# Reworked semaphore waits on the GpSimd and Vector queues of the fused two-layer graph-attention kernel

A Trainium2 kernel in raw Bass, reviewed for correctness before it was run.

## The reference

~~~python
import numpy as np
import jax
import jax.numpy as jnp
def _softmax(x, axis=-1):
    return jax.nn.softmax(x, axis=axis)
def _gelu(x):
    return jax.nn.gelu(x, approximate=True)
def _silu(x):
    return jax.nn.silu(x)
def _sigmoid(x):
    return jax.nn.sigmoid(x)
def _layernorm(x, axis=-1, eps=1e-05):
    m = jnp.mean(x, axis=axis, keepdims=True)
    v = jnp.var(x, axis=axis, keepdims=True)
    return (x - m) / jnp.sqrt(v + eps)
def _scatter_add(tgt, idx, src, axis=0):
    return tgt.at[idx].add(src)
def _segment_sum(src, seg, n):
    return jax.ops.segment_sum(src, seg, n)
kernel_name = 'mk_adj_seq_d2_adj_r2_a96eb5'
def setup_inputs(seed: int=0):
    np.random.seed(seed)
    _w = jnp.asarray
    def _rec_inputs():
        import jax
        import jax.numpy as jnp
        _gk = jax.random.key(seed)
        x = 7.22e-05 + 1 * jax.random.normal(jax.random.fold_in(_gk, 1), (128, 128, 256), jnp.float32)
        _a = jax.random.bernoulli(jax.random.fold_in(_gk, 2), 0.125, (128, 128, 128))
        _a = jnp.logical_or(_a, jnp.eye(128, dtype=bool))
        _af = _a.astype(jnp.float32)
        adj = _af
        return (x, adj)
    x, adj = _rec_inputs()
    def _L0_gnn_setup():
        import jax, jax.numpy as jnp
        import numpy as np
        BS, N, H = (8, 1024, 256)
        NEG_INF = -1000000000.0
        LEAKY_SLOPE = 0.01
        key = jax.random.key(seed)
        ks = jax.random.split(key, 8)
        feats = jax.random.normal(ks[0], (BS, N, H), dtype=jnp.float32)
        adj = jax.random.randint(ks[1], (BS, N, N), 0, 2).astype(jnp.float32)
        adj = jnp.maximum(adj, jnp.eye(N, dtype=jnp.float32)[None])
        s = 1.0 / np.sqrt(H)
        return {'feats': feats, 'adj_mat': adj, 'fc_w': jax.random.normal(ks[2], (H, H), dtype=jnp.float32) * s, 'fc_b': jax.random.normal(ks[3], (H,), dtype=jnp.float32) * s, 'q_w': jax.random.normal(ks[4], (1, H), dtype=jnp.float32) * s, 'q_b': jax.random.normal(ks[5], (1,), dtype=jnp.float32) * s, 'k_w': jax.random.normal(ks[6], (1, H), dtype=jnp.float32) * s, 'k_b': jax.random.normal(ks[7], (1,), dtype=jnp.float32) * s}
    _L0_gnn_all = _L0_gnn_setup()
    _L0_gnn_in = {k: v for k, v in _L0_gnn_all.items() if k in ('fc_w', 'fc_b', 'q_w', 'q_b', 'k_w', 'k_b')}
    del _L0_gnn_all
    def _L1_gnn_setup():
        import jax, jax.numpy as jnp
        import numpy as np
        B, N, D, H = (8, 512, 256, 8)
        DK = D // H
        LN_EPS = 1e-05
        ADJ_MIN = 1e-08
        def _layer_norm(x, gamma, beta):
            mu = jnp.mean(x, axis=-1, keepdims=True)
            var = jnp.mean(jnp.square(x - mu), axis=-1, keepdims=True)
            return (x - mu) * jax.lax.rsqrt(var + LN_EPS) * gamma + beta
        key = jax.random.key(seed)
        ks = jax.random.split(key, 12)
        x = jax.random.normal(ks[0], (B, N, D), dtype=jnp.float32)
        adj = jax.random.uniform(ks[1], (B, N, N), dtype=jnp.float32)
        adj = adj / jnp.sum(adj, axis=-1, keepdims=True)
        s = 1.0 / np.sqrt(D)
        Wq = jax.random.normal(ks[2], (D, D), dtype=jnp.float32) * s
        bq = jnp.zeros((D,), dtype=jnp.float32)
        Wk = jax.random.normal(ks[3], (D, D), dtype=jnp.float32) * s
        bk = jnp.zeros((D,), dtype=jnp.float32)
        Wv = jax.random.normal(ks[4], (D, D), dtype=jnp.float32) * s
        bv = jnp.zeros((D,), dtype=jnp.float32)
        Wo = jax.random.normal(ks[5], (D, D), dtype=jnp.float32) * s
        bo = jnp.zeros((D,), dtype=jnp.float32)
        gamma = jnp.ones((D,), dtype=jnp.float32)
        beta = jnp.zeros((D,), dtype=jnp.float32)
        return {'x': x, 'adj': adj, 'Wq': Wq, 'bq': bq, 'Wk': Wk, 'bk': bk, 'Wv': Wv, 'bv': bv, 'Wo': Wo, 'bo': bo, 'gamma': gamma, 'beta': beta}
    _L1_gnn_all = _L1_gnn_setup()
    _L1_gnn_in = {k: v for k, v in _L1_gnn_all.items() if k in ('Wq', 'bq', 'Wk', 'bk', 'Wv', 'bv', 'Wo', 'bo', 'gamma', 'beta')}
    del _L1_gnn_all
    return {'x': x, 'adj': adj, 'L0_gnn_fc_w': _L0_gnn_in['fc_w'], 'L0_gnn_fc_b': _L0_gnn_in['fc_b'], 'L0_gnn_q_w': _L0_gnn_in['q_w'], 'L0_gnn_q_b': _L0_gnn_in['q_b'], 'L0_gnn_k_w': _L0_gnn_in['k_w'], 'L0_gnn_k_b': _L0_gnn_in['k_b'], 'L1_gnn_Wq': _L1_gnn_in['Wq'], 'L1_gnn_bq': _L1_gnn_in['bq'], 'L1_gnn_Wk': _L1_gnn_in['Wk'], 'L1_gnn_bk': _L1_gnn_in['bk'], 'L1_gnn_Wv': _L1_gnn_in['Wv'], 'L1_gnn_bv': _L1_gnn_in['bv'], 'L1_gnn_Wo': _L1_gnn_in['Wo'], 'L1_gnn_bo': _L1_gnn_in['bo'], 'L1_gnn_gamma': _L1_gnn_in['gamma'], 'L1_gnn_beta': _L1_gnn_in['beta']}
def reference(x, adj, L0_gnn_fc_w, L0_gnn_fc_b, L0_gnn_q_w, L0_gnn_q_b, L0_gnn_k_w, L0_gnn_k_b, L1_gnn_Wq, L1_gnn_bq, L1_gnn_Wk, L1_gnn_bk, L1_gnn_Wv, L1_gnn_bv, L1_gnn_Wo, L1_gnn_bo, L1_gnn_gamma, L1_gnn_beta):
    import jax
    import jax.numpy as jnp
    def _L0_gnn_ref(feats, adj_mat, fc_w, fc_b, q_w, q_b, k_w, k_b):
        import jax, jax.numpy as jnp
        import numpy as np
        BS, N, H = (8, 1024, 256)
        NEG_INF = -1000000000.0
        LEAKY_SLOPE = 0.01
        feat_proj = jnp.einsum('bnh,oh->bno', feats, fc_w) + fc_b
        q = jnp.einsum('bnh,oh->bno', feat_proj, q_w) + q_b
        k = jnp.einsum('bnh,oh->bno', feat_proj, k_w) + k_b
        logits = q + jnp.swapaxes(k, 2, 1)
        masked = logits + (1.0 - adj_mat) * NEG_INF
        masked = jnp.where(masked >= 0, masked, LEAKY_SLOPE * masked)
        atten = jax.nn.softmax(masked, axis=-1)
        out = jnp.einsum('bnm,bmh->bnh', atten, feat_proj)
        return out + feats
    def _L1_gnn_ref(x, adj, Wq, bq, Wk, bk, Wv, bv, Wo, bo, gamma, beta):
        import jax, jax.numpy as jnp
        import numpy as np
        B, N, D, H = (8, 512, 256, 8)
        DK = D // H
        LN_EPS = 1e-05
        ADJ_MIN = 1e-08
        def _layer_norm(x, gamma, beta):
            mu = jnp.mean(x, axis=-1, keepdims=True)
            var = jnp.mean(jnp.square(x - mu), axis=-1, keepdims=True)
            return (x - mu) * jax.lax.rsqrt(var + LN_EPS) * gamma + beta
        b, n, d = x.shape
        q = (x @ Wq.T + bq).reshape(b, n, H, DK).transpose(0, 2, 1, 3)
        k = (x @ Wk.T + bk).reshape(b, n, H, DK).transpose(0, 2, 1, 3)
        v = (x @ Wv.T + bv).reshape(b, n, H, DK).transpose(0, 2, 1, 3)
        logits = jnp.einsum('bhqd,bhkd->bhqk', q, k) / np.sqrt(DK)
        logits = logits + jnp.log(jnp.clip(adj, ADJ_MIN, None))[:, None, :, :]
        attn = jax.nn.softmax(logits, axis=-1)
        out = jnp.einsum('bhqk,bhkd->bhqd', attn, v)
        out = out.transpose(0, 2, 1, 3).reshape(b, n, d)
        out = out @ Wo.T + bo
        return _layer_norm(x + out, gamma, beta)
    x = _L0_gnn_ref(x, adj, L0_gnn_fc_w, L0_gnn_fc_b, L0_gnn_q_w, L0_gnn_q_b, L0_gnn_k_w, L0_gnn_k_b)
    x = _L1_gnn_ref(x, adj, L1_gnn_Wq, L1_gnn_bq, L1_gnn_Wk, L1_gnn_bk, L1_gnn_Wv, L1_gnn_bv, L1_gnn_Wo, L1_gnn_bo, L1_gnn_gamma, L1_gnn_beta)
    return x
_drawn_inputs = setup_inputs
def setup_inputs(seed=0):
    import zlib
    import numpy as np
    out = dict(_drawn_inputs(seed))
    spreads = {'L1_gnn_bq': (0.0, 0.274),
     'L1_gnn_bk': (0.0, 0.8),
     'L1_gnn_bv': (0.0, 0.1),
     'L1_gnn_bo': (0.0, 0.1),
     'L1_gnn_gamma': (1.0, 0.2),
     'L1_gnn_beta': (0.0, 0.1)}
    factors = {}
    for name, (base, spread) in spreads.items():
        noise = np.random.default_rng([zlib.crc32(name.encode()), seed]).standard_normal(out[name].shape)
        drawn = base * np.exp(spread * noise) if base else spread * noise
        out[name] = jnp.asarray(drawn.astype(out[name].dtype))
    for name, factor in factors.items():
        out[name] = (out[name] * factor).astype(out[name].dtype)
    return out
~~~

## The kernel before

This version failed with a data race:

~~~text
RaceCondition: Single-core race (core 0)
READ(adj_clip) without proper synchronization with prior op WRITE(adj_clip) which is Pool instruction #11, but this READ is only synchronized with Pool instructions through #10.
Prior Instruction I-1656 :  PL TensorScalarPtr out=[dt.float32@adj_clip_set:[[512, 128], [1, 512]]] in=[dt.float32@adj_in_set:[[512, 128], [1, 512]], 0.00000001] op0=AluOpType.max reverse0=False op1=AluOpType.bypass reverse1=False apply_transpose=False is_tensor_scalar_addr=False is_scalar_tensor_tensor=False is_tensor_tensor_scan=False negate_second_output=False  update:S[clip_ready]++1
Current Instruction I-1658 :  PL TensorTensor wait:S[exp_ready0]>=1 out=[dt.float32@probs_set:[[2048, 128], [1, 512]]] in=[dt.float32@probs_set:[[2048, 128], [1, 512]], dt.float32@adj_clip_set:[[512, 128], [0, 4], [1, 128]]] op=AluOpType.mult  update:S[masked_ready0]++1
~~~

~~~python
from contextlib import ExitStack
import concourse.bass as bass
from concourse import mybir
B, N, D = 128, 128, 256
H = 8
DK = D // H
P = 128
C = D // P
HC = H // C
G = 4
T = B // G
NEG = -1.0e9
SLOPE = 0.01
CLIP = 1e-8
EPS = 1e-5
SCALE = float(DK) ** -0.5
F32 = mybir.dt.float32
ALU = mybir.AluOpType
ACT = mybir.ActivationFunctionType
AX_X = mybir.AxisListType.X
FRONT0 = ["V01", "fp1", "fp3", "V23", "AV01", "x1T01", "Q0", "K0"]
FRONT1 = ["fp0", "fp2", "kb", "ET", "AV23", "x1T23", "Q1", "K1"]
NEXT0 = [n for n in FRONT0 if n[0] != "V"]
OWN0 = [n for n in FRONT0 if n[0] == "V"]
def gat_then_attention(nc, x, xT, adj, fc_w, fc_wT, fc_b, q_w, q_b, k_w, k_b,
                       WqT, bq, WkT, bk, WvT, bv, WoT, bo, gamma, beta, out):
    with ExitStack() as ctx:
        def sb(name, *shape):
            return ctx.enter_context(nc.sbuf_tensor(name, [P, *shape], F32))
        def bank(name):
            return ctx.enter_context(nc.psum_tensor(name, [P, 512], F32))
        def sem(name):
            return ctx.enter_context(nc.semaphore(name))
        ident = sb("ident", P)
        ones = sb("ones", P)
        halves = sb("halves", 1)
        fcw_nat = sb("fcw_nat", C, D)
        fcw = sb("fcw", C, D + 2)
        qk_w = sb("qk_w", C, 2)
        fcb_col = sb("fcb_col", C)
        qkb = sb("qkb", 2)
        fcb = sb("fcb", D + 2)
        wq, wk, wv, wo = (sb(n, C, D) for n in ("wq", "wk", "wv", "wo"))
        bq_col, bk_col, bv_col = (sb(n, C) for n in ("bq_col", "bk_col", "bv_col"))
        bq_scaled = sb("bq_scaled", C)
        bo_row, gamma_row, beta_row = (sb(n, D) for n in ("bo_row", "gamma_row", "beta_row"))
        x_in = sb("x_in", G, D)
        xT_in = sb("xT_in", G, C, N)
        adj_in = sb("adj_in", G, N)
        mask = sb("mask", G, N)
        fp = sb("fp", G, D + 2)
        logit = sb("logit", G, N)
        leaky = sb("leaky", G, N)
        neg_max0 = sb("neg_max0", G)
        neg_leaky_max = sb("neg_leaky_max", G)
        exp0 = sb("exp0", G, N)
        sum0 = sb("sum0", G)
        rinv0 = sb("rinv0", G)
        exp0T = sb("exp0T", G, N)
        x1 = sb("x1", G, D)
        x1T = sb("x1T", G, C, N)
        resid = sb("resid", G, D)
        adj_clip = sb("adj_clip", G, N)
        QT = sb("QT", C, G, N)
        KT = sb("KT", C, G, HC, N)
        V = sb("V", G, D)
        neg_max = sb("neg_max", H)
        probs = sb("probs", 2, H, N)
        sums = sb("sums", H)
        rinv = sb("rinv", H)
        probsT = sb("probsT", H, N)
        OT = sb("OT", C, N)
        y = sb("y", D)
        stats = sb("stats", 6)
        mean_var = sb("mean_var", 2)
        var_eps = sb("var_eps", 1)
        rstd = sb("rstd", 1)
        centred = sb("centred", D)
        out_sb = sb("out_sb", G, D)
        s_ps = [bank("s_ps0"), bank("s_ps1")]
        pt_ps = [bank("pt_ps0"), bank("pt_ps1")]
        f_ps = [bank("f_ps0"), bank("f_ps1")]
        ot_ps = bank("ot_ps")
        y_ps = bank("y_ps")
        weights_loaded = sem("weights_loaded")
        ident_step = sem("ident_step")
        consts_ready = sem("consts_ready")
        kt_zeroed = sem("kt_zeroed")
        fold_filled = sem("fold_filled")
        fold_copied = sem("fold_copied")
        bias_step = sem("bias_step")
        bq_ready = sem("bq_ready")
        x_loaded, xT_loaded, adj_loaded = sem("x_loaded"), sem("xT_loaded"), sem("adj_loaded")
        f_filled = [sem("f_filled0"), sem("f_filled1")]
        f_drained = [sem("f_drained0"), sem("f_drained1")]
        mask_ready = sem("mask_ready")
        leaky_ready = sem("leaky_ready")
        max0_ready = sem("max0_ready")
        neg_leaky_ready = sem("neg_leaky_ready")
        exp0_ready = sem("exp0_ready")
        rinv0_ready = sem("rinv0_ready")
        resid_ready = sem("resid_ready")
        clip_ready = sem("clip_ready")
        s_filled = [sem("s_filled0"), sem("s_filled1")]
        max_ready = [sem("max_ready0"), sem("max_ready1")]
        exp_ready = [sem("exp_ready0"), sem("exp_ready1")]
        masked_ready = [sem("masked_ready0"), sem("masked_ready1")]
        sum_ready = [sem("sum_ready0"), sem("sum_ready1")]
        rinv_ready = [sem("rinv_ready0"), sem("rinv_ready1")]
        probs_ready = [sem("probs_ready0"), sem("probs_ready1")]
        pt_filled = [sem("pt_filled0"), sem("pt_filled1")]
        pt_copied = [sem("pt_copied0"), sem("pt_copied1")]
        ot_filled, ot_copied = sem("ot_filled"), sem("ot_copied")
        y_filled, y_ready = sem("y_filled"), sem("y_ready")
        stats_ready, var_ready = sem("stats_ready"), sem("var_ready")
        eps_added, rstd_ready = sem("eps_added"), sem("rstd_ready")
        centred_ready, out_ready = sem("centred_ready"), sem("out_ready")
        out_stored = [sem(f"out_stored{s}") for s in range(G)]
        x_g = x.rearrange("(t g) n d -> t n g d", g=G)
        xT_g = xT.rearrange("(t g) (c p) n -> t p g c n", g=G, p=P)
        adj_g = adj.rearrange("(t g) n m -> t n g m", g=G)
        out_g = out.rearrange("(t g) n d -> t g n d", g=G)
        def at_least(eng, semaphore, value):
            if not (isinstance(value, int) and value <= 0):
                eng.wait_ge(semaphore, value)
        def wait_apart(eng, semaphore, value):
            eng.wait_ge(semaphore, value)
            eng.wait_ge(weights_loaded, 16 * len(WEIGHTS))
        def use0(name, t, front, attn):
            order = FRONT0 if front and attn else NEXT0 if front else OWN0
            return (0 if isinstance(t, int) and t < 0 else len(NEXT0) + len(FRONT0) * t) + order.index(name)
        def use1(name, t):
            return len(FRONT1) * (t + 1) + FRONT1.index(name)
        def over_groups(eng, iteration):
            iteration(-1, True, False)
            iteration(0, True, True)
            with eng.Fori(1, T - 1) as t:
                iteration(t, True, True)
            iteration(T - 1, False, True)
        WEIGHTS = [
            (fcw_nat[:, :, :], fc_w.rearrange("(c p) n -> p c n", p=P)),
            (fcw[:, :, 0:D], fc_wT.rearrange("(c p) n -> p c n", p=P)),
            (wq[:, :, :], WqT.rearrange("(c p) n -> p c n", p=P)),
            (wk[:, :, :], WkT.rearrange("(c p) n -> p c n", p=P)),
            (wv[:, :, :], WvT.rearrange("(c p) n -> p c n", p=P)),
            (wo[:, :, :], WoT.rearrange("(c p) n -> p c n", p=P)),
            (qk_w[:, :, 0], q_w.rearrange("a (c p) -> p (a c)", p=P)),
            (qk_w[:, :, 1], k_w.rearrange("a (c p) -> p (a c)", p=P)),
            (fcb_col[:, :], fc_b.rearrange("(c p) -> p c", p=P)),
            (bq_col[:, :], bq.rearrange("(c p) -> p c", p=P)),
            (bk_col[:, :], bk.rearrange("(c p) -> p c", p=P)),
            (bv_col[:, :], bv.rearrange("(c p) -> p c", p=P)),
            (fcb[:, 0:D], fc_b.partition_broadcast(P)),
            (bo_row[:, :], bo.partition_broadcast(P)),
            (gamma_row[:, :], gamma.partition_broadcast(P)),
            (beta_row[:, :], beta.partition_broadcast(P)),
            (qkb[:, 0:1], q_b.partition_broadcast(P)),
            (qkb[:, 1:2], k_b.partition_broadcast(P)),
        ]
        block = ctx.enter_context(nc.Block())
        @block.sync
        def _(sp):
            for dst, src in WEIGHTS:
                sp.dma_start(dst, src, allow_slow_non_contiguous=True).then_inc(weights_loaded, 16)
            def load_xT(u):
                if isinstance(u, int) and u == 1:
                    sp.wait_ge(f_filled[0], NEXT0.index("fp3") + 1)
                elif not isinstance(u, int) or u > 1:
                    sp.wait_ge(f_filled[0], use0("fp3", u - 2, True, True) + 1)
                sp.dma_start(xT_in[:, :, :, :], xT_g[u]).then_inc(xT_loaded, 16)
            def load_x(u):
                if not (isinstance(u, int) and u == 0):
                    sp.wait_ge(f_drained[1], use1("AV23", u - 2) + 1)
                sp.dma_start(x_in[:, :, :], x_g[u]).then_inc(x_loaded, 16)
            def load_adj(u):
                at_least(sp, clip_ready, u)
                sp.dma_start(adj_in[:, :, :], adj_g[u]).then_inc(adj_loaded, 16)
            def store(t, s):
                sp.wait_ge(out_ready, G * t + s + 1)
                sp.dma_start(out_g[t, s], out_sb[:, s, :]).then_inc(out_stored[s], 16)
            def iteration(t, load, attn):
                if load:
                    load_xT(t + 2)
                if attn:
                    store(t, 0)
                if load:
                    load_x(t + 2)
                if attn:
                    store(t, 1)
                    store(t, 2)
                if load:
                    load_adj(t + 2)
                if attn:
                    store(t, 3)
            load_xT(0)
            load_x(0)
            load_adj(0)
            iteration(-1, True, False)
            iteration(0, True, True)
            with sp.Fori(1, T - 2) as t:
                iteration(t, True, True)
            iteration(T - 2, False, True)
            iteration(T - 1, False, True)
            for s in range(G):
                sp.wait_ge(out_stored[s], 16 * T)
        @block.tensor
        def _(pe):
            mm, tr = nc.tensor.matmul, nc.tensor.transpose
            pe.wait_ge(weights_loaded, 16 * len(WEIGHTS))
            pe.wait_ge(consts_ready, 1)
            for c in range(C):
                for o in range(C):
                    mm(y_ps[:, 2 * c:2 * c + 2], fcw_nat[:, o, c * P:(c + 1) * P], qk_w[:, o, :],
                       start=(o == 0), stop=(o == C - 1))
            for o in range(C):
                last = mm(y_ps[:, 4:6], fcb_col[:, o:o + 1].to_broadcast([P, P]), qk_w[:, o, :],
                          start=(o == 0), stop=(o == C - 1))
            last.then_inc(fold_filled, 1)
            pe.wait_ge(fold_copied, 2)
            def iteration(t, front, attn):
                u = t + 1
                def fill0(name):
                    n = use0(name, t, front, attn)
                    at_least(pe, f_drained[0], n)
                    return n
                def fill1(name):
                    n = use1(name, t)
                    at_least(pe, f_drained[1], n)
                    return n
                def projected(g):
                    b = 1 - g % 2
                    (fill1 if b else fill0)(f"fp{g}")
                    for c in range(C):
                        last = mm(f_ps[b][:, 0:D + 2], xT_in[:, g, c, :], fcw[:, c, :],
                                  start=(c == 0), stop=(c == C - 1))
                    last.then_inc(f_filled[b], 1)
                def values(name, g0):
                    fill0(name)
                    for g in (g0, g0 + 1):
                        for c in range(C):
                            last = mm(f_ps[0][:, (g - g0) * D:(g - g0 + 1) * D], x1T[:, g, c, :], wv[:, c, :],
                                      start=(c == 0), stop=(c == C - 1))
                    last.then_inc(f_filled[0], 1)
                def scores(s):
                    n = G * t + s
                    for h2 in range(C):
                        at_least(pe, exp_ready[h2], n)
                        mm(s_ps[h2][:, :], QT[:, h2, s, :], KT[:, h2, s, :, :],
                           start=True, stop=True).then_inc(s_filled[h2], 1)
                def transpose_probs(s):
                    n = G * t + s
                    for h2 in range(C):
                        at_least(pe, pt_copied[h2], n)
                        pe.wait_ge(probs_ready[h2], n + 1)
                        for h in range(HC):
                            last = tr(pt_ps[h2][:, h * N:(h + 1) * N], probs[:, s % 2, h2 * HC + h, :], ident[:, :])
                        last.then_inc(pt_filled[h2], 1)
                def attend(s):
                    n = G * t + s
                    at_least(pe, ot_copied, n)
                    if s == 0:
                        pe.wait_ge(f_drained[0], use0("V01", t, front, attn) + 1)
                    if s == 2:
                        pe.wait_ge(f_drained[0], use0("V23", t, front, attn) + 1)
                    for h2 in range(C):
                        pe.wait_ge(pt_copied[h2], n + 1)
                        for h in range(HC):
                            f0 = (h2 * HC + h) * DK
                            last = mm(ot_ps[h * DK:(h + 1) * DK, h2 * N:(h2 + 1) * N], V[:, s, f0:f0 + DK],
                                      probsT[:, h2 * HC + h, :], start=True, stop=True)
                    last.then_inc(ot_filled, 1)
                def project_out(s):
                    n = G * t + s
                    at_least(pe, y_ready, n)
                    pe.wait_ge(ot_copied, n + 1)
                    for c in range(C):
                        last = mm(y_ps[:, 0:D], OT[:, c, :], wo[:, c, :], start=(c == 0), stop=(c == C - 1))
                    last.then_inc(y_filled, 1)
                def aggregate(g0):
                    b = g0 // 2
                    (fill1 if b else fill0)("AV23" if b else "AV01")
                    for g in (g0, g0 + 1):
                        last = mm(f_ps[b][:, (g - g0) * D:(g - g0 + 1) * D], exp0T[:, g, :], fp[:, g, 0:D],
                                  start=True, stop=True)
                    last.then_inc(f_filled[b], 1)
                def transpose_x1(g0):
                    b = g0 // 2
                    (fill1 if b else fill0)("x1T23" if b else "x1T01")
                    for g in (g0, g0 + 1):
                        for c in range(C):
                            last = tr(f_ps[b][:, ((g - g0) * C + c) * N:((g - g0) * C + c + 1) * N],
                                      x1[:, g, c * P:(c + 1) * P], ident[:, :])
                    last.then_inc(f_filled[b], 1)
                def project(name, w, o):
                    (fill1 if o else fill0)(name)
                    for c in range(C):
                        last = mm(f_ps[o][:, :], w[:, c, o * P:(o + 1) * P], x1T[:, :, c, :],
                                  start=(c == 0), stop=(c == C - 1))
                    last.then_inc(f_filled[o], 1)
                if attn:
                    pe.wait_ge(f_drained[0], (len(NEXT0) + len(FRONT0) * t))
                    pe.wait_ge(f_drained[1], len(FRONT1) * (t + 1))
                    scores(0)
                    values("V01", 0)
                if front:
                    pe.wait_ge(xT_loaded, 16 * (u + 1))
                    for g in range(G):
                        projected(g)
                if attn:
                    scores(1)
                    transpose_probs(0)
                if front:
                    fill1("kb")
                    pe.wait_ge(f_drained[0], use0("fp3", t, front, attn) + 1)
                    for g in range(G):
                        last = mm(f_ps[1][:, g * N:(g + 1) * N], fp[:, g, D + 1:D + 2].to_broadcast([P, P]),
                                  ident[:, :], start=True, stop=True)
                    last.then_inc(f_filled[1], 1)
                if attn:
                    values("V23", 2)
                    attend(0)
                    project_out(0)
                    scores(2)
                    transpose_probs(1)
                if front:
                    fill1("ET")
                    for g in range(G):
                        pe.wait_ge(exp0_ready, G * u + g + 1)
                        last = tr(f_ps[1][:, g * N:(g + 1) * N], exp0[:, g, :], ident[:, :])
                    last.then_inc(f_filled[1], 1)
                    pe.wait_ge(f_drained[1], use1("ET", t) + 1)
                    aggregate(0)
                if attn:
                    attend(1)
                if front:
                    aggregate(2)
                if attn:
                    project_out(1)
                if front:
                    transpose_x1(0)
                    transpose_x1(2)
                if attn:
                    scores(3)
                    transpose_probs(2)
                if front:
                    pe.wait_ge(f_drained[0], use0("x1T01", t, front, attn) + 1)
                    pe.wait_ge(f_drained[1], use1("x1T23", t) + 1)
                    project("Q0", wq, 0)
                if attn:
                    attend(2)
                if front:
                    project("Q1", wq, 1)
                if attn:
                    project_out(2)
                if front:
                    project("K0", wk, 0)
                if attn:
                    transpose_probs(3)
                if front:
                    project("K1", wk, 1)
                if attn:
                    attend(3)
                    project_out(3)
            over_groups(pe, iteration)
        @block.scalar
        def _(act):
            fn = nc.scalar.activation
            def iteration(t, front, attn):
                u = t + 1
                def exp_half(s, h2):
                    act.wait_ge(max_ready[h2], G * t + s + 1)
                    for h in range(HC):
                        last = fn(probs[:, s % 2, h2 * HC + h, :], s_ps[h2][:, h * N:(h + 1) * N], ACT.Exp,
                                  bias=neg_max[:, h2 * HC + h:h2 * HC + h + 1])
                    last.then_inc(exp_ready[h2], 1)
                def copy_pt(s):
                    act.wait_ge(pt_filled[0], G * t + s + 1)
                    fn(probsT[:, 0:HC, :], pt_ps[0][:, :], ACT.Copy).then_inc(pt_copied[0], 1)
                def copy_ot(s):
                    act.wait_ge(ot_filled, G * t + s + 1)
                    for c in range(C):
                        last = fn(OT[:, c, :], ot_ps[:, c * N:(c + 1) * N], ACT.Identity, bias=bv_col[:, c:c + 1])
                    last.then_inc(ot_copied, 1)
                def copy_v(name, g0):
                    act.wait_ge(f_filled[0], use0(name, t, front, attn) + 1)
                    fn(V[:, g0:g0 + 2, :], f_ps[0][:, :], ACT.Copy).then_inc(f_drained[0], 1)
                def copy_q(o):
                    act.wait_ge(f_filled[o], (use1("Q1", t) if o else use0("Q0", t, front, attn)) + 1)
                    fn(QT[:, o, :, :], f_ps[o][:, :], ACT.Identity, bias=bq_scaled[:, o:o + 1],
                       scale=SCALE).then_inc(f_drained[o], 1)
                def copy_k(o):
                    act.wait_ge(f_filled[o], (use1("K1", t) if o else use0("K0", t, front, attn)) + 1)
                    for h in range(HC):
                        q = slice(h * DK, (h + 1) * DK)
                        last = fn(KT[q, o, :, h, :], f_ps[o][q, :], ACT.Identity, bias=bk_col[q, o:o + 1])
                    last.then_inc(f_drained[o], 1)
                if attn:
                    exp_half(0, 0)
                    exp_half(0, 1)
                    copy_v("V01", 0)
                    exp_half(1, 0)
                    copy_pt(0)
                    exp_half(1, 1)
                    copy_v("V23", 2)
                    copy_ot(0)
                if front:
                    act.wait_ge(leaky_ready, u + 1)
                    act.wait_ge(neg_leaky_ready, u + 1)
                    for g in range(G):
                        fn(exp0[:, g, :], leaky[:, g, :], ACT.Exp, bias=neg_leaky_max[:, g:g + 1],
                           accum_out=sum0[:, g:g + 1]).then_inc(exp0_ready, 1)
                if attn:
                    exp_half(2, 0)
                    copy_pt(1)
                    exp_half(2, 1)
                if front:
                    act.wait_ge(f_filled[1], use1("ET", t) + 1)
                    fn(exp0T[:, :, :], f_ps[1][:, :], ACT.Copy).then_inc(f_drained[1], 1)
                if attn:
                    copy_ot(1)
                if front:
                    act.wait_ge(f_filled[0], use0("x1T01", t, front, attn) + 1)
                    fn(x1T[:, 0:2, :, :], f_ps[0][:, :], ACT.Copy).then_inc(f_drained[0], 1)
                    act.wait_ge(f_filled[1], use1("x1T23", t) + 1)
                    fn(x1T[:, 2:4, :, :], f_ps[1][:, :], ACT.Copy).then_inc(f_drained[1], 1)
                if attn:
                    exp_half(3, 0)
                    copy_pt(2)
                    exp_half(3, 1)
                if front:
                    copy_q(0)
                if attn:
                    copy_ot(2)
                if front:
                    copy_q(1)
                    copy_k(0)
                if attn:
                    copy_pt(3)
                if front:
                    copy_k(1)
                if attn:
                    copy_ot(3)
            act.wait_ge(weights_loaded, 16 * len(WEIGHTS))
            fn(bq_scaled[:, :], bq_col[:, :], ACT.Copy, scale=SCALE).then_inc(bq_ready, 1)
            act.wait_ge(bq_ready, 1)
            act.wait_ge(kt_zeroed, 1)
            over_groups(act, iteration)
        @block.vector
        def _(dve):
            v = nc.vector
            def iteration(t, front, attn):
                u = t + 1
                def row_max(s):
                    for h2 in range(C):
                        dve.wait_ge(s_filled[h2], G * t + s + 1)
                        v.tensor_reduce(neg_max[:, h2 * HC:(h2 + 1) * HC],
                                        s_ps[h2][:, :].rearrange("p (h n) -> p h n", h=HC), AX_X, ALU.max,
                                        negate=True).then_inc(max_ready[h2], 1)
                def row_sum(s, h2):
                    n = G * t + s
                    hs = slice(h2 * HC, (h2 + 1) * HC)
                    dve.wait_ge(masked_ready[h2], n + 1)
                    v.tensor_reduce(sums[:, hs], probs[:, s % 2, hs, :], AX_X, ALU.add).then_inc(sum_ready[h2], 1)
                    dve.wait_ge(sum_ready[h2], n + 1)
                    v.reciprocal(rinv[:, hs], sums[:, hs]).then_inc(rinv_ready[h2], 1)
                def copy_pt(s):
                    dve.wait_ge(pt_filled[1], G * t + s + 1)
                    v.tensor_copy(probsT[:, HC:H, :],
                                  pt_ps[1][:, :].rearrange("p (h n) -> p h n", h=HC)).then_inc(pt_copied[1], 1)
                def project_drain(g):
                    b = 1 - g % 2
                    name = f"fp{g}"
                    dve.wait_ge(f_filled[b], (use1(name, t) if b else use0(name, t, front, attn)) + 1)
                    v.tensor_tensor(fp[:, g, :], f_ps[b][:, 0:D + 2], fcb[:, :], ALU.add).then_inc(f_drained[b], 1)
                def add_residual(s):
                    n = G * t + s
                    dve.wait_ge(y_filled, n + 1)
                    if s == 0:
                        dve.wait_ge(resid_ready, t + 1)
                    v.tensor_tensor(y[:, :], y_ps[:, 0:D], resid[:, s, :], ALU.add).then_inc(y_ready, 1)
                    dve.wait_ge(y_ready, n + 1)
                    v.bn_stats(stats[:, :], y[:, :]).then_inc(stats_ready, 1)
                    at_least(dve, rstd_ready, n)
                    wait_apart(dve, stats_ready, n + 1)
                    v.bn_aggr(mean_var[:, :], stats[:, :]).then_inc(var_ready, 1)
                def normalise(s):
                    n = G * t + s
                    dve.wait_ge(var_ready, n + 1)
                    v.scalar_tensor_tensor(centred[:, :], y[:, :], mean_var[:, 0:1], gamma_row[:, :],
                                           ALU.subtract, ALU.mult).then_inc(centred_ready, 1)
                    dve.wait_ge(centred_ready, n + 1)
                    dve.wait_ge(rstd_ready, n + 1)
                    at_least(dve, out_stored[s], 16 * t)
                    v.scalar_tensor_tensor(out_sb[:, s, :], centred[:, :], rstd[:, 0:1], beta_row[:, :],
                                           ALU.mult, ALU.add).then_inc(out_ready, 1)
                def first_layer(g0):
                    b = g0 // 2
                    dve.wait_ge(f_filled[b], (use1("AV23", t) if b else use0("AV01", t, front, attn)) + 1)
                    if g0 == 0:
                        dve.wait_ge(rinv0_ready, u + 1)
                        at_least(dve, resid_ready, u)
                        dve.wait_ge(x_loaded, 16 * (u + 1))
                    for g in (g0, g0 + 1):
                        last = v.scalar_tensor_tensor(x1[:, g, :], f_ps[b][:, (g - g0) * D:(g - g0 + 1) * D],
                                                      rinv0[:, g:g + 1], x_in[:, g, :], ALU.mult, ALU.add)
                    last.then_inc(f_drained[b], 1)
                if attn:
                    row_max(0)
                    row_sum(0, 0)
                if front:
                    project_drain(0)
                if attn:
                    row_sum(0, 1)
                if front:
                    for g in range(1, G):
                        project_drain(g)
                if attn:
                    row_max(1)
                    copy_pt(0)
                    row_sum(1, 0)
                if front:
                    dve.wait_ge(f_filled[1], use1("kb", t) + 1)
                    dve.wait_ge(mask_ready, u + 1)
                    dve.wait_ge(f_drained[0], use0("fp3", t, front, attn) + 1)
                    dve.wait_ge(f_drained[1], use1("fp2", t) + 1)
                    for g in range(G):
                        last = v.scalar_tensor_tensor(logit[:, g, :], f_ps[1][:, g * N:(g + 1) * N],
                                                      fp[:, g, D:D + 1], mask[:, g, :], ALU.add, ALU.add)
                    last.then_inc(f_drained[1], 1)
                    dve.wait_ge(f_drained[1], use1("kb", t) + 1)
                    v.tensor_reduce(neg_max0[:, :], logit[:, :, :], AX_X, ALU.max, negate=True).then_inc(max0_ready, 1)
                    v.scalar_tensor_tensor(leaky[:, :, :], logit[:, :, :], SLOPE, logit[:, :, :],
                                           ALU.mult, ALU.max).then_inc(leaky_ready, 1)
                    dve.wait_ge(max0_ready, u + 1)
                    v.scalar_tensor_tensor(neg_leaky_max[:, :], neg_max0[:, :], SLOPE, neg_max0[:, :],
                                           ALU.mult, ALU.min).then_inc(neg_leaky_ready, 1)
                if attn:
                    row_sum(1, 1)
                    add_residual(0)
                    normalise(0)
                    row_max(2)
                    copy_pt(1)
                    row_sum(2, 0)
                if front:
                    dve.wait_ge(exp0_ready, G * (u + 1))
                    v.reciprocal(rinv0[:, :], sum0[:, :]).then_inc(rinv0_ready, 1)
                    first_layer(0)
                if attn:
                    row_sum(2, 1)
                if front:
                    first_layer(2)
                if attn:
                    add_residual(1)
                    normalise(1)
                    row_max(3)
                    copy_pt(2)
                    row_sum(3, 0)
                    row_sum(3, 1)
                    add_residual(2)
                    normalise(2)
                    copy_pt(3)
                    add_residual(3)
                    normalise(3)
            v.memset(KT[:, :, :, :, :], 0.0).then_inc(kt_zeroed, 1)
            dve.wait_ge(weights_loaded, 16 * len(WEIGHTS))
            dve.wait_ge(fold_filled, 1)
            v.tensor_copy(fcw[:, :, D:D + 2],
                          y_ps[:, 0:4].rearrange("p (c w) -> p c w", c=C)).then_inc(fold_copied, 1)
            v.tensor_tensor(fcb[:, D:D + 2], y_ps[:, 4:6], qkb[:, :], ALU.add).then_inc(fold_copied, 1)
            dve.wait_ge(fold_copied, 2)
            over_groups(dve, iteration)
        @block.gpsimd
        def _(pool):
            g_ = nc.gpsimd
            def iteration(t, front, attn):
                u = t + 1
                def mask_probs(s):
                    for h2 in range(C):
                        hs = slice(h2 * HC, (h2 + 1) * HC)
                        pool.wait_ge(exp_ready[h2], G * t + s + 1)
                        g_.tensor_tensor(probs[:, s % 2, hs, :], probs[:, s % 2, hs, :],
                                         adj_clip[:, s:s + 1, :].to_broadcast([P, HC, N]),
                                         ALU.mult).then_inc(masked_ready[h2], 1)
                def scale_probs(s):
                    for h2 in range(C):
                        hs = slice(h2 * HC, (h2 + 1) * HC)
                        pool.wait_ge(rinv_ready[h2], G * t + s + 1)
                        g_.tensor_tensor(probs[:, s % 2, hs, :], probs[:, s % 2, hs, :],
                                         rinv[:, hs].unsqueeze(2).to_broadcast([P, HC, N]),
                                         ALU.mult).then_inc(probs_ready[h2], 1)
                def inverse_deviation(s):
                    n = G * t + s
                    wait_apart(pool, var_ready, n + 1)
                    g_.tensor_scalar(var_eps[:, :], mean_var[:, 1:2], EPS, None, ALU.add).then_inc(eps_added, 1)
                    pool.wait_ge(eps_added, n + 1)
                    at_least(pool, out_ready, n)
                    g_.tensor_tensor(rstd[:, :], var_eps[:, :], halves[:, :], ALU.pow).then_inc(rstd_ready, 1)
                if attn:
                    mask_probs(0)
                    scale_probs(0)
                    g_.tensor_tensor(resid[:, :, :], x1[:, :, :],
                                     bo_row[:, :].unsqueeze(1).to_broadcast([P, G, D]),
                                     ALU.add).then_inc(resid_ready, 1)
                if front:
                    if not (isinstance(u, int) and u == 0):
                        pool.wait_ge(f_drained[1], use1("kb", t - 1) + 1)
                    wait_apart(pool, adj_loaded, 16 * (u + 1))
                    g_.tensor_scalar(mask[:, :, :], adj_in[:, :, :], 1.0, -NEG, ALU.subtract,
                                     ALU.mult).then_inc(mask_ready, 1)
                if attn:
                    mask_probs(1)
                    scale_probs(1)
                    inverse_deviation(0)
                    mask_probs(2)
                    scale_probs(2)
                    inverse_deviation(1)
                    mask_probs(3)
                    scale_probs(3)
                    inverse_deviation(2)
                    inverse_deviation(3)
                if front:
                    g_.tensor_scalar(adj_clip[:, :, :], adj_in[:, :, :], CLIP, None, ALU.max).then_inc(clip_ready, 1)
            g_.memset(ident[:, :], 0.0).then_inc(ident_step, 1)
            g_.memset(ones[:, :], 1.0)
            g_.memset(halves[:, :], -0.5).then_inc(ident_step, 1)
            pool.wait_ge(ident_step, 2)
            g_.affine_select(out=ident[:, :], in_=ident[:, :], compare_op=ALU.not_equal, fill=1.0, base=0,
                             pattern=[[-1, P]], channel_multiplier=1).then_inc(consts_ready, 1)
            pool.wait_ge(consts_ready, 1)
            pool.wait_ge(weights_loaded, 16 * len(WEIGHTS))
            over_groups(pool, iteration)
_INS = ["x", "xT", "adj", "fc_w", "fc_wT", "fc_b", "q_w", "q_b", "k_w", "k_b",
        "WqT", "bq", "WkT", "bk", "WvT", "bv", "WoT", "bo", "gamma", "beta"]
def kernel(x, adj, L0_gnn_fc_w, L0_gnn_fc_b, L0_gnn_q_w, L0_gnn_q_b, L0_gnn_k_w, L0_gnn_k_b,
           L1_gnn_Wq, L1_gnn_bq, L1_gnn_Wk, L1_gnn_bk, L1_gnn_Wv, L1_gnn_bv, L1_gnn_Wo, L1_gnn_bo,
           L1_gnn_gamma, L1_gnn_beta):
    import numpy as np
    import concourse.bacc as bacc
    from concourse.bass_utils import run_bass_kernel_spmd
    given = dict(
        x=x, xT=np.transpose(np.asarray(x), (0, 2, 1)), adj=adj,
        fc_w=L0_gnn_fc_w, fc_wT=np.asarray(L0_gnn_fc_w).T, fc_b=L0_gnn_fc_b,
        q_w=L0_gnn_q_w, q_b=L0_gnn_q_b, k_w=L0_gnn_k_w, k_b=L0_gnn_k_b,
        WqT=np.asarray(L1_gnn_Wq).T, bq=L1_gnn_bq, WkT=np.asarray(L1_gnn_Wk).T, bk=L1_gnn_bk,
        WvT=np.asarray(L1_gnn_Wv).T, bv=L1_gnn_bv, WoT=np.asarray(L1_gnn_Wo).T, bo=L1_gnn_bo,
        gamma=L1_gnn_gamma, beta=L1_gnn_beta,
    )
    nc = bacc.Bacc("TRN2", target_bir_lowering=False, num_devices=1)
    arrays, args = {}, []
    for name in _INS:
        a = np.ascontiguousarray(given[name])
        arrays[f"in_{name}"] = a
        args.append(nc.dram_tensor(f"in_{name}", a.shape, mybir.dt.from_np(a.dtype), kind="ExternalInput").ap())
    out = nc.dram_tensor("out", (B, N, D), F32, kind="ExternalOutput").ap()
    gat_then_attention(nc, *args, out)
    r = run_bass_kernel_spmd(nc, [arrays], core_ids=[0])
    return r.results[0]["out"]
~~~

## The change

The change orders GpSimd's reads of the clipped adjacency tile behind the GpSimd instruction that wrote it for the same group. It also regroups waits: the adjacency-load wait and the mask-reuse wait move ahead of the residual add. The wait on the just-computed value now comes before or after its companion wait in a different order. The arithmetic, the tiles and the software pipeline over 32 groups stay as they were.

~~~diff
--- before.py
+++ after.py
@@ -123,10 +123,10 @@
         def at_least(eng, semaphore, value):
             if not (isinstance(value, int) and value <= 0):
                 eng.wait_ge(semaphore, value)
         def wait_apart(eng, semaphore, value):
+            eng.wait_ge(weights_loaded, 16 * len(WEIGHTS))
             eng.wait_ge(semaphore, value)
-            eng.wait_ge(weights_loaded, 16 * len(WEIGHTS))
         def use0(name, t, front, attn):
             order = FRONT0 if front and attn else NEXT0 if front else OWN0
             return (0 if isinstance(t, int) and t < 0 else len(NEXT0) + len(FRONT0) * t) + order.index(name)
         def use1(name, t):
@@ -479,10 +479,10 @@
                         dve.wait_ge(resid_ready, t + 1)
                     v.tensor_tensor(y[:, :], y_ps[:, 0:D], resid[:, s, :], ALU.add).then_inc(y_ready, 1)
                     dve.wait_ge(y_ready, n + 1)
                     v.bn_stats(stats[:, :], y[:, :]).then_inc(stats_ready, 1)
+                    wait_apart(dve, stats_ready, n + 1)
                     at_least(dve, rstd_ready, n)
-                    wait_apart(dve, stats_ready, n + 1)
                     v.bn_aggr(mean_var[:, :], stats[:, :]).then_inc(var_ready, 1)
                 def normalise(s):
                     n = G * t + s
                     dve.wait_ge(var_ready, n + 1)
@@ -595,17 +595,20 @@
                     pool.wait_ge(eps_added, n + 1)
                     at_least(pool, out_ready, n)
                     g_.tensor_tensor(rstd[:, :], var_eps[:, :], halves[:, :], ALU.pow).then_inc(rstd_ready, 1)
                 if attn:
+                    pool.wait_ge(clip_ready, t + 1)
                     mask_probs(0)
                     scale_probs(0)
+                if front:
+                    pool.wait_ge(adj_loaded, 16 * (u + 1))
+                    if not (isinstance(u, int) and u == 0):
+                        pool.wait_ge(f_drained[1], use1("kb", t - 1) + 1)
+                if attn:
                     g_.tensor_tensor(resid[:, :, :], x1[:, :, :],
                                      bo_row[:, :].unsqueeze(1).to_broadcast([P, G, D]),
                                      ALU.add).then_inc(resid_ready, 1)
                 if front:
-                    if not (isinstance(u, int) and u == 0):
-                        pool.wait_ge(f_drained[1], use1("kb", t - 1) + 1)
-                    wait_apart(pool, adj_loaded, 16 * (u + 1))
                     g_.tensor_scalar(mask[:, :, :], adj_in[:, :, :], 1.0, -NEG, ALU.subtract,
                                      ALU.mult).then_inc(mask_ready, 1)
                 if attn:
                     mask_probs(1)
~~~

## The check

The check is the build for the chip, then a run in the instruction-level simulator with its race detector on. The run must end, and the outputs must be finite and agree with the reference within bounds. The ways it can end:

A. it passes
B. a data race: two accesses to the same memory (SBUF, PSUM or DRAM) that nothing orders, a PSUM bank conflict among them
C. a semaphore race: a wait that different increments can meet, or an increment or clear that is not ordered with a wait and can change what the wait sees
D. deadlock or hang: instructions wait on each other for ever, whether the build finds the cycle, the simulator stops, or the run times out
E. NaN or inf turns up in an output or on the way
F. wrong values: finite, but they differ from the reference by more than the check allows
G. a read of memory that was never written or still holds another tile's data, or an access out of bounds
H. the build refuses the kernel: no space, an operand or instruction that the hardware rules do not allow, or a check of the builder such as low-precision accumulation
I. the chip stops the program with an error

## The review, before the run

**The reported race.** `adj_clip` is written at the end of GpSimd's front half and read by `mask_probs` in the next trip. The printed report shows that the race detector takes program order between these two GpSimd instructions as no order, so a wait or an explicit drain is required.
- `pool.wait_ge(clip_ready, t + 1)` now stands before `mask_probs(0)`. Trip -1 raises `clip_ready` to 1 and trip 0 waits for 1. Trips -1 to 30 give 32 increments, and trip 31 waits for 32.
- Reverse direction: the next clip overwrites `adj_clip` after `mask_probs(3)` has read it. `scale_probs(3)` waits on both `rinv_ready` semaphores, which follow `masked_ready` through Vector, so that is ordered.

**Hoisted waits, deadlock.** In trip t GpSimd now blocks on `adj_loaded >= 16*(t+2)` before `resid`.
- That load is issued in sync trip t-1. It needs `clip_ready >= t+1` and `out_ready` up to 4(t-1)+3, all produced in trip t-1.
- `f_drained[1] >= 8t+3` is the kb drain of trip t-1. For t=0 the values are 32 and 3, both met by trip -1.
- Nothing in trip t-1 waits on the delayed `resid`, so there is no cycle.
- A walk through one full trip over PE, ACT, Vector and GpSimd found every wait already produced or produced upstream.

**`mask` and `resid`.**
- `mask` still follows both waits in program order.
- `resid` reads `x1` and overwrites what `add_residual(3)` read. `scale_probs(0)` waits for `rinv_ready >= 4t+1`, and Vector raises it after both earlier uses.
- `first_layer` waits `resid_ready >= u` before it rewrites `x1`.

**`bn_aggr` and `wait_apart`.** The waits are conjunctive, so their order does not change what is guaranteed.
- `bn_aggr(n)` still has `stats_ready >= n+1` and `rstd_ready >= n`. The latter also covers GpSimd's read of `mean_var`.
- `var_eps` reuse is ordered because `var_ready` follows `rstd_ready` through Vector.
- `rstd` reuse is guarded by `out_ready >= n`.
- The swap can change which wait rides on the instruction itself. Register-valued waits already sit directly before other GpSimd and Vector instructions, so no rule is visible against it.

**Shared counters.** `f_drained[0]` and `f_drained[1]` are raised by both ACT and Vector.
- Each fill waits for every earlier drain (`at_least(pe, f_drained[0], n)`) and each drain waits for its fill, so the increments form one chain.
- Bank 0 takes 6 uses in trip -1 and 8 per full trip; bank 1 takes 8 per front trip. `FRONT0`, `FRONT1` and `OWN0` match PE's issue order.

**DMA semaphores.** `xT_loaded`, `x_loaded`, `adj_loaded` and each `out_stored[s]` have one transfer in flight. `weights_loaded` is only awaited at its full 288.

**Same-engine hazards on Vector.**
- `y`, `stats`, `mean_var`, `sums`, `logit` and `fp` have explicit waits for their reads after writes.
- `centred` reuse is covered when `y_ready` is awaited, since that instruction follows the previous output write.

**PSUM.**
- `s_ps` goes PE, Vector, ACT, then PE through `exp_ready`.
- `pt_ps`, `ot_ps` and `y_ps` have fill/copy handshakes.
- By the Trainium skill's PSUM page, `start` clears written-bits over the bank but keeps data. Every accumulation group finishes before the next group in its bank starts, so no partial sum is lost.

**Buffers.**
- `probs` slots alternate, and `scores(s)` follows `transpose_probs(s-2)` on PE.
- `probsT`, `OT`, `V`, `x1T`, `QT` and `KT` are rewritten only after a later PE fill. `KT` zero padding is ordered by `kt_zeroed`.

**Numerics.**
- Masked logits reach about -1e7 after the leaky slope and exponentiate to 0.
- The log-adjacency term becomes a multiply by the clipped adjacency.
- Softmax rows sum to 1, so adding `bv` after attention is right.
- Diagonal adjacency is 1, which keeps denominators positive.

**Least trusted place.** The reordered `wait_apart` deserves the least trust: its name suggests the earlier order deliberately kept a wait off `bn_aggr` and GpSimd `tensor_scalar`. Second is the attention half, which the failed run barely entered.

Chances: A 0.77, B 0.08, C 0.03, D 0.04, E 0.01, F 0.02, G 0.01, H 0.03, I 0.01.

Forecast: A.

## The result

The version passed the check.

## Why

**The clipped adjacency.** The failed run names two GpSimd instructions: the write with `update:S[clip_ready]++1` and the read with `wait:S[exp_ready0]>=1`. In `G * t + s + 1` a value of 1 means t=0, s=0, so the read is the first multiply of `mask_probs(0)` in trip 0, and the only earlier write is trip -1's. The new line `pool.wait_ge(clip_ready, t + 1)` stands directly before that call.
- Counts: trip -1 raises the semaphore to 1, and trip t-1 raises it to t+1. Trip 31 waits for 32, which trips -1 to 30 supply.
- Slips: a wait for `t` would be zero in trip 0 and leave the reported pair open. A wait for `t + 2` would stop the queue on an increment that stands later in the same queue.
- No other changed line lies between that write and that read, so this wait is what closes the report.

**The way back.** The next clip overwrites `adj_clip` after `mask_probs(3)` has read it. `scale_probs(3)` waits for `rinv_ready[h2]` at 4t+4, and Vector raises that only after `masked_ready[h2]` at 4t+4.

**The adjacency load.** `at_least(sp, clip_ready, u)` names the clip alone, though the mask also reads `adj_in`. The clip follows the mask on the same queue in every front trip. The failed report says "synchronized with Pool instructions through #10", which shows the detector counting all instructions up to the one awaited.

**The hoisted waits.** In code order GpSimd now has `adj_loaded`, then `f_drained[1]`, then `resid`, then `mask`.
- Trip t's load is issued in sync trip t-1. It needs `clip_ready` at t+1, and ahead of it in the sync queue stand output stores and the `xT` and `x` loads, whose waits are also met by work of trip t-1.
- Delaying `resid` cannot starve Vector. In every front trip Vector waits `mask_ready` before `add_residual(0)` and before `first_layer`, which are where it waits on `resid_ready`. The mask already needed both hoisted waits, and `resid` preceded it before the change too.
- In trip 31 there is no front half, so neither hoisted wait exists there.
- The mask remains protected: `use1("kb", t - 1) + 1` is 8t+3, the drain that last read it, and both waits still precede the write.

**The swapped waits.** Two waits in a row require both conditions in either order. `weights_loaded` is already full on both queues, since each waits for it before `over_groups`. For `bn_aggr`, `rstd_ready` at n was already awaited by `normalise` of the preceding tile, so its place in the pair cannot stall anything new. Dropping the value wait `stats_ready` would be the dangerous slip: `bn_aggr` would then read `stats` with no semaphore after `bn_stats`.

**What is not settled.** The passing run covers the whole change at once. Whether the version with only the `clip_ready` wait would pass is not run, so the need for the hoist and the swaps is unknown. The earlier run reported one race and shows nothing about the code after it. The pass is what clears the later trips and the numbers.

## On a chip

The pass does not show how the chip behaves under this kernel's dense completion increments from several engines: the Trainium skill's VectorE page records a trn2 fault in which high-rate increments from one engine can deadlock another. No chip run is shown.

## The review in hindsight

The forecast was right. The deciding step was the count for `clip_ready`: "Trip -1 raises `clip_ready` to 1 and trip 0 waits for 1", carried through to 32 in trip 31, together with the reverse path through `rinv_ready` and `masked_ready`.

One place has a shorter proof, and another was closed less firmly than the code allowed. On the hoist, the review gave the counts and said that nothing in trip t-1 waits on the delayed `resid`, which rules out a cycle; its walk through a full trip is only summarised. The shorter proof is that Vector waits `mask_ready` before it waits on `resid_ready` in every front trip, so the hoist adds no dependency for it.

On the place it trusted least, it inferred a purpose from the name `wait_apart` and kept the doubt open. For `bn_aggr` the `rstd_ready` value was already awaited in the preceding `normalise`, which makes that order immaterial for synchronisation; the build-rule side was settled only by the run.

It also did not discuss reuse of `adj_in`, where the load waits for the clip and not for the mask. The queue order of the mask before the clip, whose completion the load awaits, closes that.

## What to carry to other kernels

When one GpSimd instruction reads what an earlier GpSimd instruction wrote, look for a wait on the semaphore of the writer or of a later GpSimd compute instruction, or on one raised after such a semaphore was awaited (as `rinv_ready` is after `masked_ready`), or for an explicit drain, even across a loop trip; program order alone did not satisfy the race detector here. Count that wait with numbers in the first and last trips, because one too low can leave the race and one too high can wait on an increment further down the same queue. When a wait is moved earlier in a queue, list the instructions it now delays and check whether their consumers already waited on the same thing.
